# A change to a kernel

A Trainium2 kernel in Tile for eight cores. Each change is traced through the code before it is run; then its result is given, and at the end why.

## The inputs

From the reference program:

~~~python
kernel_name = 'mk_audio_tower_d1_tok_audfeat2048_r4_b63ad5'
~~~

The reference program's inputs, by name, type and shape, before any split over the cores:

~~~text
x: bfloat16 [128, 375, 64]
L0_tok_W: bfloat16 [1024, 512]
L0_tok_b: bfloat16 [512]
L0_tok_g1: bfloat16 [1024]
L0_tok_b1: bfloat16 [1024]
L0_tok_g2: bfloat16 [512]
L0_tok_b2: bfloat16 [512]
L0_attn_Wq: bfloat16 [512, 16, 128]
L0_attn_Wk: bfloat16 [512, 4, 128]
L0_attn_Wv: bfloat16 [512, 4, 128]
L0_attn_Wo: bfloat16 [2048, 512]
L0_ffn_gate_w: bfloat16 [512, 8]
L0_ffn_w1: bfloat16 [8, 512, 448]
L0_ffn_w2: bfloat16 [8, 448, 512]
L0_ffn_w3: bfloat16 [8, 512, 448]
L0_ffn_sw1: bfloat16 [512, 448]
L0_ffn_sw2: bfloat16 [448, 512]
L0_ffn_sw3: bfloat16 [512, 448]
L0_ffn_expert_bias: bfloat16 [8]
~~~

## The kernel

This version passes the check below.

~~~python
from concourse import mybir
import concourse.bass as bass
from concourse.masks import make_identity
from concourse.replica_groups import get_cc_xor_peer_info
F32 = mybir.dt.float32
F32R = mybir.dt.float32r
BF = mybir.dt.bfloat16
ACT = mybir.ActivationFunctionType
ALU = mybir.AluOpType
AX = mybir.AxisListType
NB = 16
NP = 23
NT = NB * NP
TS = [(0, 128), (128, 128), (256, 112)]
H, G, D = 16, 4, 128
E, HID = 8, 448
KB = 1024
EW = 3584 + 2048
def input_shard_spec():
    return {"x": (("core_a", "core_b", "hbm"), None, None)}
def kernel(tc, ins, outs):
    nc = tc.nc
    out = outs[0]
    x = ins["x"]
    with tc.sbuf_pool(name="wexp", bufs=1) as o1, tc.sbuf_pool(name="ovB", bufs=1) as ob, \
         tc.sbuf_pool(name="ovC", bufs=1) as oc, \
         tc.sbuf_pool(name="wts", bufs=1) as wp, tc.sbuf_pool(name="act", bufs=1) as ap, \
         tc.sbuf_pool(name="tmp", bufs=2) as tp:
        nc.scalar.preload_act_table_set("natural_log_exp_and_others")
        xt = [o1.tile([128, 1024], BF, name=f"xt{i}", offset=2 * KB * i) for i in range(3)]
        wtok = o1.tile([128, 8, 512], BF, name="wtok", offset=6 * KB)
        wr = o1.tile([128, 8, 512], F32R, name="wr", offset=14 * KB)
        xT = o1.tile([128, 8, NT], F32R, name="xT", offset=30 * KB)
        def load_x(q, i, row, b0, nb, p0, np_):
            src = x[b0:b0 + nb, p0 * 16:(p0 + np_) * 16, :].rearrange("b (p i) f -> b p (i f)", i=16)
            dst = xt[i][row:row + nb * np_, :]
            if nb == 1:
                q.dma_start(out=dst, in_=src[0])
            else:
                q.dma_start(out=dst.rearrange("(b p) f -> b p f", p=np_), in_=src)
        vecs = wp.tile([16, 128], BF, name="vecs")
        brow = wp.tile([1, 512], BF, name="brow")
        pieces = []
        for b in range(NB):
            t0 = b * NP
            while t0 < (b + 1) * NP:
                i = t0 // 128
                t1 = min((b + 1) * NP, (i + 1) * 128)
                pieces.append((i, t0 - i * 128, b, 1, t0 - b * NP, t1 - t0))
                t0 = t1
        nc.sync.dma_start(out=vecs[0:8, :], in_=ins["L0_tok_g1"].rearrange("(k p) -> k p", p=128))
        nc.scalar.dma_start(out=vecs[8:16, :], in_=ins["L0_tok_b1"].rearrange("(k p) -> k p", p=128))
        for j, pc in enumerate(pieces):
            load_x((nc.sync, nc.scalar)[j % 2] if j < 10 else nc.gpsimd, *pc)
        wsrc = ins["L0_tok_W"].rearrange("(k p) h -> p k h", p=128)
        qs = [nc.sync, nc.scalar]
        for j in range(4):
            qs[j % 2].dma_start(out=wtok[:, 2 * j:2 * j + 2, :], in_=wsrc[:, 2 * j:2 * j + 2, :])
        nc.scalar.dma_start(out=brow[:], in_=ins["L0_tok_b"].rearrange("(o h) -> o h", o=1))
        bc = o1.tile([128, 2, 512], BF, name="bc", offset=42 * KB)
        for j, nm in enumerate(["L0_tok_g2", "L0_tok_b2"]):
            nc.gpsimd.dma_start(out=bc[:, j, :], in_=ins[nm][:].partition_broadcast(128))
        ebias = wp.tile([128, 8], BF, name="ebias")
        nc.gpsimd.dma_start(out=ebias[:], in_=ins["L0_ffn_expert_bias"][:].partition_broadcast(128))
        wk = ob.tile([128, 4, 512], BF, name="wk", offset=0)
        nc.sync.dma_start(out=wk[:], in_=ins["L0_attn_Wk"].rearrange("(k p) h d -> p k (h d)", p=128))
        wv = ob.tile([128, 4, 512], BF, name="wv", offset=4 * KB)
        nc.sync.dma_start(out=wv[:], in_=ins["L0_attn_Wv"].rearrange("(k p) h d -> p k (h d)", p=128))
        wq = [oc.tile([128, 4, 512], BF, name=f"wq{g}", offset=4 * g * KB) for g in range(G)]
        qsrc = ins["L0_attn_Wq"].rearrange("(k p) h d -> p k (h d)", p=128)
        for g in range(G):
            nc.sync.dma_start(out=wq[g][:], in_=qsrc[:, :, g * 512:(g + 1) * 512])
        wo = [ob.tile([128, 4, 512], BF, name=f"wo{g}", offset=(8 + 4 * g) * KB) for g in range(G)]
        osrc = ins["L0_attn_Wo"].rearrange("(h p) c -> p h c", p=128)
        for g in range(G):
            nc.sync.dma_start(out=wo[g][:], in_=osrc[:, 4 * g:4 * g + 4, :])
        wg = wp.tile([128, 4, 8], BF, name="wg")
        nc.sync.dma_start(out=wg[:], in_=ins["L0_ffn_gate_w"].rearrange("(k p) e -> p k e", p=128))
        def load_ffn(t, s1, s3, s2):
            a = t[:, 0:3584].rearrange("p (k c) -> p k c", k=4)
            c = t[:, 3584:EW].rearrange("p (k c) -> p k c", k=4)
            s1 = s1.rearrange("(k p) h -> p k h", p=128)
            s3 = s3.rearrange("(k p) h -> p k h", p=128)
            nc.sync.dma_start(out=a[:, :, 0:384], in_=s1[:, :, 0:384])
            nc.sync.dma_start(out=a[:, :, 512:896], in_=s3[:, :, 0:384])
            nc.sync.dma_start(out=a[:, :, 384:448], in_=s3[:, :, 384:448])
            nc.sync.dma_start(out=a[:, :, 448:512], in_=s1[:, :, 384:448])
            nc.sync.dma_start(out=c[:, 0:3, :], in_=s2[0:384, :].rearrange("(k p) c -> p k c", p=128))
            nc.sync.dma_start(out=c[0:64, 3, :], in_=s2[384:448, :])
        wsh = wp.tile([128, EW], BF, name="wsh")
        load_ffn(wsh[:], ins["L0_ffn_sw1"], ins["L0_ffn_sw3"], ins["L0_ffn_sw2"])
        ident = wp.tile([128, 128], BF, name="ident")
        make_identity(nc, ident[:])
        identF = wp.tile([128, 128], F32, name="identF")
        nc.gpsimd.tensor_copy(identF[:], ident[:])
        ones = wp.tile([128, 128], BF, name="ones")
        nc.vector.memset(ones[:], 1.0)
        eps6 = wp.tile([128, 1], F32, name="eps6")
        nc.vector.memset(eps6[:], 1e-6)
        eps5 = wp.tile([128, 1], F32, name="eps5")
        nc.vector.memset(eps5[:], 1e-5)
        lnsc = wp.tile([128, 1], F32, name="lnsc")
        nc.vector.memset(lnsc[:], -0.5 * 4.852030263919617)
        iota8 = wp.tile([128, 3, 8], F32, name="iota8")
        nc.gpsimd.iota(iota8[:], pattern=[[0, 3], [1, 8]], base=0, channel_multiplier=0,
                       allow_small_or_imprecise_dtypes=True)
        wgr = wp.tile([128, 4, 8], F32R, name="wgr")
        def rstd_of(var, eps, P, nm):
            r = tp.tile([128, 1], F32, name="rs_" + nm, tag="rstd", bufs=6)
            nc.scalar.activation(r[:P], var, ACT.Ln, bias=eps[:P])
            nc.scalar.activation(r[:P], r[:P], ACT.Exp, scale=-0.5)
            return r
        def stats(src_chunks, P):
            nch = len(src_chunks)
            st = tp.tile([128, nch, 6], F32, name="st", tag=f"st{nch}", bufs=3)
            for j, s in enumerate(src_chunks):
                nc.vector.bn_stats(st[:P, j, :], s)
            mv = tp.tile([128, 2], F32, name="mv", tag="mv", bufs=6)
            nc.vector.bn_aggr(mv[:P], st[:P])
            return mv
        def neg_mean_rstd(mv, r, P):
            nb = tp.tile([128, 1], F32, name="nb", tag="nb", bufs=4)
            nc.vector.tensor_scalar(nb[:P], mv[:P, 0:1], r[:P], -1.0, ALU.mult, ALU.mult)
            return nb
        h1 = [ap.tile([128, 512], F32, name=f"h1_{i}") for i in range(3)]
        OC = 16 * KB
        xqT = oc.tile([128, 4, NT], BF, name="xqT", offset=OC)
        xqP = oc.tile([128, 4, NB, 32], BF, name="xqP", offset=OC + 3 * KB)
        kT = oc.tile([128, G, NT], BF, name="kT", offset=OC + 7 * KB)
        vt = oc.tile([128, 4, 512], BF, name="vt", offset=OC + 10 * KB)
        prob = [oc.tile([92, NB, 32], BF, name=f"prob{g}", offset=OC + (14 + g) * KB) for g in range(G)]
        oT = oc.tile([128, H, NT], BF, name="oT", offset=OC + 18 * KB)
        for g in range(G):
            nc.gpsimd.memset(prob[g][:], 0.0)
        nc.gpsimd.memset(xqP[:], 0.0)
        gb = wp.tile([128, 16], F32, name="gb")
        gbr = wp.tile([128, 8, 2], F32R, name="gbr")
        pick1 = wp.tile([1, 2], BF, name="pick1")
        nc.vector.memset(pick1[:], 0.0)
        nc.vector.memset(pick1[:, 1:2], 1.0)
        cs = o1.tile([2, 512], F32R, name="cs", offset=47 * KB)
        with tc.psum_pool(name="ps1", bufs=1) as pp:
            pv_ = pp.tile([128, 16], BF, name="pvec", tag="sm", bufs=2)
            nc.tensor.transpose(pv_[:], vecs[:], ident[0:16, 0:16])
            nc.vector.tensor_copy(gb[:], pv_[:])
            nc.vector.tensor_copy(gbr[:], pv_[:].rearrange("p (t k) -> p k t", t=2))
            mx_, ep_ = [], []
            for i, (t0, P) in enumerate(TS):
                for q in range(2):
                    ptr = pp.tile([128, 4, 128], BF, name="ptr", tag="tr", bufs=3)
                    for k in range(4):
                        nc.tensor.transpose(ptr[:, k, :P], xt[i][:P, (4 * q + k) * 128:(4 * q + k + 1) * 128], ident[:P, :P])
                    for k in range(4):
                        kk = 4 * q + k
                        if k % 2:
                            nc.scalar.activation(xT[:, kk, t0:t0 + P], ptr[:, k, :P], ACT.Copy, scale=gb[:, kk:kk + 1])
                        else:
                            nc.vector.tensor_scalar_mul(xT[:, kk, t0:t0 + P], ptr[:, k, :P], gb[:, kk:kk + 1])
                mv = stats([xt[i][:P, 0:512], xt[i][:P, 512:1024]], P)
                ms = tp.tile([128, 2], F32, name="ms", tag="ms", bufs=3)
                nc.vector.tensor_scalar_mul(ms[:P, 0:1], mv[:P, 0:1], -1.0)
                nc.scalar.activation(ms[:P, 1:2], mv[:P, 1:2], ACT.Ln, bias=eps6[:P])
                nc.scalar.activation(ms[:P, 1:2], ms[:P, 1:2], ACT.Exp, scale=0.5)
                epb = tp.tile([128, 1], F32, name="epb", tag="epb", bufs=3)
                nc.vector.tensor_scalar(epb[:P], mv[:P, 1:2], 1e-6, 1e-6, ALU.add, ALU.mult)
                ep_.append(epb)
                pm = pp.tile([2, 128], F32, name="pm", tag="sm", bufs=2)
                nc.tensor.transpose(pm[:, :P], ms[:P, :], identF[:P, :P])
                al = tp.tile([2, 128], F32R, name="al", tag="al", bufs=3)
                nc.vector.tensor_copy(al[:, :P], pm[:, :P])
                mx_.append(al)
            for k in range(8):
                if k % 2:
                    nc.scalar.copy(wr[:, k, :], wtok[:, k, :])
                else:
                    nc.vector.tensor_copy(wr[:, k, :], wtok[:, k, :])
            pcs = pp.tile([2, 512], F32, name="pcs", tag="sm", bufs=2)
            pw = []
            for i, (t0, P) in enumerate(TS):
                ps = pp.tile([128, 512], F32, name="ps", tag="mm", bufs=3)
                for k in range(8):
                    if i == 0:
                        nc.tensor.matmul(pcs[:], gbr[:, k, :], wr[:, k, :], start=(k == 0), stop=False)
                    nc.tensor.matmul(ps[:P], xT[:, k, t0:t0 + P], wr[:, k, :], start=(k == 0), stop=False)
                if i == 0:
                    nc.tensor.matmul(pcs[:], pick1[:], brow[:], start=False, stop=True)
                    nc.scalar.copy(cs[:], pcs[:])
                pw.append(ps)
            for i, (t0, P) in enumerate(TS):
                nc.tensor.matmul(pw[i][:P], mx_[i][:, :P], cs[:], start=False, stop=True)
            hs, rs, ms = [], [], []
            for i, (t0, P) in enumerate(TS):
                mv = stats([pw[i][:P]], P)
                r = tp.tile([128, 1], F32, name="rs_b", tag="rstd", bufs=6)
                nc.scalar.activation(r[:P], mv[:P, 1:2], ACT.Ln, bias=ep_[i][:P])
                nc.scalar.activation(r[:P], r[:P], ACT.Exp, scale=-0.5)
                hh = o1.tile([128, 512], F32, name=f"hh{i}", offset=(51 + 2 * i) * KB)
                nc.vector.scalar_tensor_tensor(hh[:P], pw[i][:P], mv[:P, 0:1], bc[:P, 0, :], ALU.subtract, ALU.mult)
                nc.vector.scalar_tensor_tensor(h1[i][:P], hh[:P], r[:P], bc[:P, 1, :], ALU.mult, ALU.add)
                mv = stats([h1[i][:P]], P)
                r = rstd_of(mv[:P, 1:2], eps5, P, "c")
                nb = neg_mean_rstd(mv, r, P)
                xq = o1.tile([128, 512], BF, name=f"xq{i}", offset=(57 + i) * KB)
                nc.scalar.activation(xq[:P], h1[i][:P], ACT.Identity, bias=nb[:P], scale=r[:P])
                pt2 = pp.tile([128, 4, 128], BF, name="pt2", tag="tr", bufs=3)
                for k in range(4):
                    nc.tensor.transpose(pt2[:, k, :P], xq[:P, k * 128:(k + 1) * 128], ident[:P, :P])
                nc.scalar.copy(xqT[:, :, t0:t0 + P], pt2[:, :, :P])
        h2 = h1
        xfT = oc.tile([128, 4, NT], BF, name="xfT", offset=0)
        xfR = oc.tile([128, 4, NT], F32R, name="xfR", offset=3 * KB)
        with tc.psum_pool(name="ps2", bufs=1) as pp:
            def mm_bank():
                return pp.tile([128, 512], F32, name="mmb", tag="mm", bufs=4)
            nc.vector.tensor_copy(xqP[:, :, :, 0:NP], xqT[:].rearrange("p k (b t) -> p k b t", t=NP))
            ks = []
            for g in range(G):
                pk = mm_bank()
                for k in range(4):
                    nc.tensor.matmul(pk[:, :NT], wk[:, k, g * 128:(g + 1) * 128], xqT[:, k, :NT],
                                     start=(k == 0), stop=(k == 3))
                kr = o1.tile([128, NT], BF, name=f"kr{g}", offset=60 * KB + g * 736)
                nc.vector.tensor_copy(kr[:], pk[:, :NT])
                ksq = o1.tile([128, NT], BF, name=f"ksq{g}", offset=63 * KB + g * 736)
                nc.scalar.activation(ksq[:], pk[:, :NT], ACT.Square)
                ks.append((kr, ksq))
            wx = o1.tile([128, E, EW], BF, name="wx", offset=0)
            for e in (6, 7, 0, 1, 2, 3, 4, 5):
                load_ffn(wx[:, e, :], ins["L0_ffn_w1"][e], ins["L0_ffn_w3"][e], ins["L0_ffn_w2"][e])
            def emit_k2(g):
                kr, ksq = ks[g]
                pks = pp.tile([128, 512], F32, name="pks", tag="S", bufs=1)
                nc.tensor.matmul(pks[:, :NT], ones[:], ksq[:], start=True, stop=True)
                rk = tp.tile([128, NT], F32, name="rk", tag="rk", bufs=2)
                nc.scalar.activation(rk[:], pks[:, :NT], ACT.Ln, bias=eps6[:], scale=1.0 / 128)
                nc.scalar.activation(rk[:], rk[:], ACT.Exp, scale=-0.5)
                nc.vector.tensor_mul(kT[:, g, :], kr[:], rk[:])
            def emit_v(bb):
                pvv = mm_bank()
                for k in range(4):
                    nc.tensor.matmul(pvv[:], xqP[:, k, 4 * bb:4 * bb + 4, :], wv[:, k, :], start=(k == 0), stop=(k == 3))
                nc.scalar.copy(vt[:, bb, :], pvv[:])
            st_ = {}
            def emit_q(g):
                qT = tp.tile([128, NB, 4, NP], BF, name="qT", tag="qT")
                qsq = tp.tile([128, NB, 4, NP], BF, name="qsq", tag="qsq")
                for hh_ in range(4):
                    pq = mm_bank()
                    for k in range(4):
                        nc.tensor.matmul(pq[:, :NT], wq[g][:, k, hh_ * 128:(hh_ + 1) * 128], xqT[:, k, :NT],
                                         start=(k == 0), stop=(k == 3))
                    pqv = pq[:, :NT].rearrange("p (b t) -> p b t", t=NP)
                    if hh_ % 2 == 0:
                        nc.vector.tensor_copy(qT[:, :, hh_, :], pqv)
                    else:
                        nc.scalar.copy(qT[:, :, hh_, :], pqv)
                nc.vector.tensor_mul(qsq[:], qT[:], qT[:])
                st_["q", g] = (qT, qsq)
            def emit_s(g):
                qT, qsq = st_["q", g]
                pS = pp.tile([92, 512], F32, name="pS", tag="S", bufs=1)
                S = pS[:, 0:NT].rearrange("p (b t) -> p b t", t=NP)
                pr = pS[:, NT:NT + NB]
                for b in range(NB):
                    nc.tensor.matmul(S[:, b, :], qT[:, b], kT[:, g, b * NP:(b + 1) * NP],
                                     start=True, stop=True)
                for b in range(NB):
                    nc.tensor.matmul(pr[:, b:b + 1], qsq[:, b], ones[:, 0:1], start=True, stop=True)
                rq = tp.tile([92, NB], F32, name="rq", tag="rq")
                nc.scalar.activation(rq[:], pr, ACT.Ln, bias=eps6[:92], scale=1.0 / 128)
                nc.scalar.activation(rq[:], rq[:], ACT.Exp, bias=lnsc[:92], scale=-0.5)
                mx = tp.tile([92, NB], F32, name="mx", tag="mx")
                nc.vector.reduce_max(mx[:], S, axis=AX.X)
                sc = tp.tile([92, NB, NP], F32, name="sc", tag="sc")
                nc.vector.tensor_sub(sc[:], S, mx[:].unsqueeze(2).to_broadcast([92, NB, NP]))
                nc.vector.tensor_mul(sc[:], sc[:], rq[:].unsqueeze(2).to_broadcast([92, NB, NP]))
                nc.scalar.activation(sc[:], sc[:], ACT.Exp)
                st_["s", g] = sc
            def emit_p(g):
                sc = st_["s", g]
                sm = tp.tile([92, NB], F32, name="sm", tag="sm")
                nc.vector.reduce_sum(sm[:], sc[:], axis=AX.X)
                nc.vector.reciprocal(sm[:], sm[:])
                nc.vector.tensor_mul(prob[g][:, :, 0:NP], sc[:], sm[:].unsqueeze(2).to_broadcast([92, NB, NP]))
            def emit_t(g):
                pT = pp.tile([128, 4, 92], BF, name="pT", tag="mm", bufs=4)
                for bb in range(4):
                    nc.tensor.transpose(pT[:, bb, :], prob[g][:, 4 * bb:4 * bb + 4, :], ident[:92, :92])
                PT = tp.tile([128, 4, 92], BF, name="PT", tag="PT")
                nc.vector.tensor_copy(PT[:], pT[:])
                st_["t", g] = PT
            def emit_pv(g):
                PT = st_["t", g]
                for j in range(4):
                    po = mm_bank()
                    for bb in range(4):
                        nc.tensor.matmul(po[:, bb * 92:(bb + 1) * 92],
                                         vt[32 * j:32 * j + NP, bb, g * 128:(g + 1) * 128],
                                         PT[32 * j:32 * j + NP, bb, :], start=True, stop=True)
                    dst = oT[:, 4 * g:4 * g + 4, :].rearrange("p h (bb j t) -> p j bb h t", j=4, t=NP)[:, j]
                    src = po[:, :NT].rearrange("p (bb h t) -> p bb h t", h=4, t=NP)
                    if j % 2:
                        nc.scalar.copy(dst, src)
                    else:
                        nc.vector.tensor_copy(dst, src)
            pso = [pp.tile([128, 512], F32, name=f"pso{i}", tag=f"wo{i}", bufs=1) for i in range(3)]
            def emit_wo(g, i):
                t0, P = TS[i]
                for h in range(4 * g, 4 * g + 4):
                    nc.tensor.matmul(pso[i][:P], oT[:, h, t0:t0 + P], wo[g][:, h % 4, :], start=(h == 0), stop=(h == H - 1))
            emit_k2(0)
            emit_q(0)
            emit_k2(1)
            emit_v(0)
            emit_v(1)
            emit_k2(2)
            emit_v(2)
            emit_v(3)
            emit_k2(3)
            emit_s(0)
            emit_q(1)
            emit_p(0)
            emit_s(1)
            emit_t(0)
            emit_q(2)
            emit_pv(0)
            emit_p(1)
            emit_s(2)
            emit_t(1)
            emit_q(3)
            emit_pv(1)
            emit_p(2)
            emit_s(3)
            emit_t(2)
            for i in range(3):
                emit_wo(0, i)
            emit_pv(2)
            emit_p(3)
            for i in range(3):
                emit_wo(1, i)
            emit_t(3)
            for i in range(2):
                emit_wo(2, i)
            emit_pv(3)
            emit_wo(2, 2)
            xfs = []
            for i, (t0, P) in enumerate(TS):
                emit_wo(3, i)
            for i, (t0, P) in enumerate(TS):
                nc.vector.tensor_add(h2[i][:P], pso[i][:P], h1[i][:P])
                mv = stats([h2[i][:P]], P)
                r = rstd_of(mv[:P, 1:2], eps5, P, "d")
                xf = tp.tile([128, 512], F32, name="xf", tag="hh", bufs=2)
                nc.vector.tensor_scalar(xf[:P], h2[i][:P], mv[:P, 0:1], r[:P], ALU.subtract, ALU.mult)
                pt2 = mm_bank()
                p4 = pt2[:].rearrange("p (k t) -> p k t", k=4)
                for k in range(4):
                    nc.tensor.transpose(p4[:, k, :P], xf[:P, k * 128:(k + 1) * 128], identF[:P, :P])
                nc.vector.tensor_copy(xfT[:, :, t0:t0 + P], p4[:, :, :P])
                nc.scalar.copy(xfR[:, :, t0:t0 + P], p4[:, :, :P])
        scT = oc.tile([8, NT], BF, name="scT", offset=9 * KB)
        nc.vector.tensor_copy(wgr[:], wg[:])
        sel = oc.tile([8, 8, 128], BF, name="sel", offset=10 * KB)
        nc.vector.tensor_copy(sel[:], ident[0:8, 0:8].unsqueeze(2).to_broadcast([8, 8, 128]))
        lg = ap.tile([128, 3, 8], F32, name="lg")
        nc.vector.memset(lg[:], 0.0)
        wsc = ap.tile([128, 3, 8], BF, name="wsc")
        mine = oc.tile([128, 3, 512], BF, name="mine", offset=12 * KB)
        nc.gpsimd.memset(mine[96:128, 2, :], 0.0)
        every = ob.tile([128, 8, 3, 512], BF, name="every", offset=0)
        hT = oc.tile([128, 9, 4, NT], BF, name="hT", offset=OC)
        with tc.psum_pool(name="ps4", bufs=1) as pp:
            def ffn_in(e, src, c0, c1):
                n = c1 - c0
                wt = wsh[:] if e < 0 else wx[:, e, :]
                a = wt[:, 0:3584].rearrange("p (k c) -> p k c", k=4)
                hv = hT[:, e + 1]
                for m in range(4):
                    pa = pp.tile([128, 512], F32, name="pa", tag="mm", bufs=5)
                    sl = tp.tile([128, NT], BF, name="sl", tag="sl", bufs=3)
                    if m < 3:
                        pg = pp.tile([128, 512], F32, name="pg", tag="mm", bufs=5)
                        for w, pw in ((0, pa), (1, pg)):
                            for k in range(4):
                                nc.tensor.matmul(pw[:, :n], a[:, k, w * 512 + m * 128:w * 512 + (m + 1) * 128], src[:, k, c0:c1],
                                                 start=(k == 0), stop=(k == 3))
                        nc.scalar.activation(sl[:, :n], pa[:, :n], ACT.Silu)
                        nc.vector.tensor_mul(hv[:, m, c0:c1], sl[:, :n], pg[:, :n])
                    else:
                        for k in range(4):
                            nc.tensor.matmul(pa[:, :n], a[:, k, 384:512], src[:, k, c0:c1],
                                             start=(k == 0), stop=(k == 3))
                        nc.scalar.activation(sl[0:64, :n], pa[64:128, :n], ACT.Silu)
                        nc.vector.tensor_mul(hv[0:64, m, c0:c1], sl[0:64, :n], pa[0:64, :n])
            pl = pp.tile([128, 3, 8], F32, name="pl", tag="pl")
            for i, (t0, P) in enumerate(TS):
                for k in range(4):
                    nc.tensor.matmul(pl[:P, i, :], xfR[:, k, t0:t0 + P], wgr[:, k, :], start=(k == 0), stop=(k == 3))
                nc.vector.tensor_copy(lg[:P, i, :], pl[:P, i, :])
                if i == 1:
                    ffn_in(-1, xfT, 0, 256)
            ffn_in(-1, xfT, 256, NT)
            def sm_tile(nm, w=8):
                return tp.tile([128, 3, w], F32, name=nm, tag=nm, bufs=1)
            def b8(t):
                return t[:].to_broadcast([128, 3, 8])
            nm = sm_tile("nm", 1)
            nc.vector.tensor_reduce(nm[:], lg[:], axis=AX.X, op=ALU.max)
            se = sm_tile("se")
            nc.vector.tensor_sub(se[:], lg[:], b8(nm))
            nc.scalar.activation(se[:], se[:], ACT.Exp)
            ssum = sm_tile("ssum", 1)
            nc.vector.reduce_sum(ssum[:], se[:], axis=AX.X)
            nc.vector.reciprocal(ssum[:], ssum[:])
            nc.vector.tensor_mul(se[:], se[:], b8(ssum))
            sb_ = sm_tile("sb_")
            nc.vector.tensor_add(sb_[:], se[:], ebias[:].unsqueeze(1).to_broadcast([128, 3, 8]))
            picks = []
            for rnd in range(2):
                m = sm_tile(f"m{rnd}", 1)
                nc.vector.tensor_reduce(m[:], sb_[:], axis=AX.X, op=ALU.max)
                eq = sm_tile(f"eq{rnd}")
                nc.vector.tensor_tensor(eq[:], sb_[:], b8(m), ALU.is_lt)
                nc.vector.scalar_tensor_tensor(eq[:], eq[:], 16.0, iota8[:], ALU.mult, ALU.add)
                ix = sm_tile(f"ix{rnd}", 1)
                nc.vector.tensor_reduce(ix[:], eq[:], axis=AX.X, op=ALU.min)
                oh = sm_tile(f"oh{rnd}")
                nc.vector.tensor_tensor(oh[:], iota8[:], b8(ix), ALU.is_equal)
                picks.append(oh)
                if rnd == 0:
                    nc.vector.scalar_tensor_tensor(sb_[:], oh[:], -1e30, sb_[:], ALU.mult, ALU.add)
            msk = sm_tile("msk")
            nc.vector.tensor_add(msk[:], picks[0][:], picks[1][:])
            nc.vector.tensor_mul(wsc[:], se[:], msk[:])
            pst = pp.tile([8, 3, 128], BF, name="pst", tag="pl")
            for i, (t0, P) in enumerate(TS):
                nc.tensor.transpose(pst[:, i, :P], wsc[:P, i, :], ident[:P, :P])
                nc.vector.tensor_copy(scT[:, t0:t0 + P], pst[:, i, :P])
            for e in range(E):
                src = tp.tile([128, 4, NT], BF, name="xs", tag="qT")
                pb = pp.tile([128, 512], F32, name="pb", tag="mm", bufs=5)
                nc.tensor.matmul(pb[:, :NT], sel[:, e, :], scT[:], start=True, stop=True)
                nc.vector.tensor_tensor(src[:], xfT[:], pb[:, :NT].unsqueeze(1).to_broadcast([128, 4, NT]), ALU.mult)
                ffn_in(e, src, 0, NT)
            for i, (t0, P) in enumerate(TS):
                py = pp.tile([128, 512], F32, name="py", tag="py", bufs=2)
                for e in range(-1, E):
                    wt = wsh[:] if e < 0 else wx[:, e, :]
                    c = wt[:, 3584:EW].rearrange("p (k c) -> p k c", k=4)
                    for k in range(4):
                        hi = 64 if k == 3 else 128
                        nc.tensor.matmul(py[:P], hT[0:hi, e + 1, k, t0:t0 + P], c[0:hi, k, :],
                                         start=(e < 0 and k == 0), stop=(e == E - 1 and k == 3))
                nc.vector.tensor_add(mine[:P, i, :], py[:P], h2[i][:P])
        of = out.rearrange("(r b) p c -> r (b p) c", r=8)
        with tc.collective(replica_groups=[list(range(8))], shared_outs=[every[:]], sems=3) as cc:
            for arm in tc.SwitchCoreId([mybir.EngineType.Pool]):
                rank = arm.logical % 8
                if rank != 0:
                    info = get_cc_xor_peer_info(arm.logical, rank, node_id_4=arm.node_id_4)
                    for i, (t0, P) in enumerate(TS):
                        cc.remote_dma(every[:, rank, i, :], mine[:, i, :], remote_sem=cc.sems[i],
                                      pid=info.peer_pid, routing_id=info.peer_routing_id,
                                      dma_engine_mask=info.peer_dma_mask)
                else:
                    cc.wait_entry_barrier(synchronizes=[every[:]])
                    need = sum(bin(get_cc_xor_peer_info(arm.logical + r, r, node_id_4=arm.node_id_4).peer_dma_mask).count("1")
                               for r in range(1, 8))
                    for i, (t0, P) in enumerate(TS):
                        nc.gpsimd.dma_start(out=of[0, t0:t0 + P, :], in_=mine[:P, i, :])
                        cc.wait_inc(cc.sems[i], need, acquire=[every[:, :, i, :]])
                        nc.gpsimd.dma_start(out=of[1:8, t0:t0 + P, :].rearrange("r p c -> p r c"), in_=every[:P, 1:8, i, :])
~~~

## The check

Each version is built for the chip and then run in the instruction-level simulator with its race detector on. The run must end, and the outputs must be finite and agree with the reference within bounds. A version can fail by a data race, a semaphore race, a deadlock, NaN or inf, wrong values, a read of memory that it has not written, or a refusal by the build. The simulator fills memory that was never written with NaN and refuses most reads of bytes that still belong to an earlier tile. Tile gives a tile its slot at its first write; tiles of one tag take their slots in the order in which the code first writes them, while other ready work may be reordered; a deadlock over slots is found when the kernel is built. The race detector takes semaphore waits and drains, with what follows from them, as order. Queue order serves between TensorE's matmuls and transposes, except in the row-tile case below; on another engine it does not order a compute instruction's write after an earlier compute instruction's read, whatever the distance. It also counts as data races, when nothing orders them, two engines on one PSUM bank and 32-partition quadrant, reads included; two matmuls from different row tiles of one tiling mode into one bank and quadrant; and two Pool instructions in which different Q7 cores both read or both write the same 16 partitions, the cores being counted from each operand's start partition. A wait on an engine's compute instruction covers its earlier compute instructions. Most reads of SBUF or PSUM bytes last written under another tensor's name are refused, padding included.

## Change 1, to the kernel above

~~~diff
--- before.py
+++ after.py
@@ -4,6 +4,8 @@
 from concourse.replica_groups import get_cc_xor_peer_info
 F32 = mybir.dt.float32
 F32R = mybir.dt.float32r
+I32 = mybir.dt.int32
+ET = mybir.EngineType
 BF = mybir.dt.bfloat16
 ACT = mybir.ActivationFunctionType
 ALU = mybir.AluOpType
@@ -105,6 +107,16 @@
         nc.gpsimd.iota(iota8[:], pattern=[[0, 3], [1, 8]], base=0, channel_multiplier=0,
                        allow_small_or_imprecise_dtypes=True)
         wgr = wp.tile([128, 4, 8], F32R, name="wgr")
+        tri = wp.tile([128, 128], BF, name="tri")
+        nc.gpsimd.memset(tri[:], 1.0)
+        nc.gpsimd.affine_select(tri[:], tri[:], pattern=[[1, 128]], compare_op=ALU.is_gt, fill=0.0, base=0,
+                                channel_multiplier=-1)
+        ones8 = wp.tile([128, 8], F32, name="ones8")
+        nc.vector.memset(ones8[:], 1.0)
+        slotid = wp.tile([128, 6], F32, name="slotid")
+        nc.gpsimd.iota(slotid[:], pattern=[[128, 6]], base=0, channel_multiplier=1, allow_small_or_imprecise_dtypes=True)
+        rsel = wp.tile([2, 2, 128], F32, name="rsel")
+        nc.vector.tensor_copy(rsel[:], identF[0:2, 0:2].unsqueeze(2).to_broadcast([2, 2, 128]))
         def rstd_of(var, eps, P, nm):
             r = tp.tile([128, 1], F32, name="rs_" + nm, tag="rstd", bufs=6)
             nc.scalar.activation(r[:P], var, ACT.Ln, bias=eps[:P])
@@ -128,10 +140,8 @@
         xqP = oc.tile([128, 4, NB, 32], BF, name="xqP", offset=OC + 3 * KB)
         kT = oc.tile([128, G, NT], BF, name="kT", offset=OC + 7 * KB)
         vt = oc.tile([128, 4, 512], BF, name="vt", offset=OC + 10 * KB)
-        prob = [oc.tile([92, NB, 32], BF, name=f"prob{g}", offset=OC + (14 + g) * KB) for g in range(G)]
-        oT = oc.tile([128, H, NT], BF, name="oT", offset=OC + 18 * KB)
-        for g in range(G):
-            nc.gpsimd.memset(prob[g][:], 0.0)
+        PB = 55 * KB
+        oT = oc.tile([128, H, NT], BF, name="oT", offset=OC + 14 * KB)
         nc.gpsimd.memset(xqP[:], 0.0)
         gb = wp.tile([128, 16], F32, name="gb")
         gbr = wp.tile([128, 8, 2], F32R, name="gbr")
@@ -208,6 +218,7 @@
                 nc.scalar.copy(xqT[:, :, t0:t0 + P], pt2[:, :, :P])
         h2 = h1
         xfT = oc.tile([128, 4, NT], BF, name="xfT", offset=0)
+        xfB = oc.tile([128, 3, 512], BF, name="xfB", offset=9 * KB)
         xfR = oc.tile([128, 4, NT], F32R, name="xfR", offset=3 * KB)
         with tc.psum_pool(name="ps2", bufs=1) as pp:
             def mm_bank():
@@ -224,9 +235,16 @@
                 ksq = o1.tile([128, NT], BF, name=f"ksq{g}", offset=63 * KB + g * 736)
                 nc.scalar.activation(ksq[:], pk[:, :NT], ACT.Square)
                 ks.append((kr, ksq))
-            wx = o1.tile([128, E, EW], BF, name="wx", offset=0)
-            for e in (6, 7, 0, 1, 2, 3, 4, 5):
-                load_ffn(wx[:, e, :], ins["L0_ffn_w1"][e], ins["L0_ffn_w3"][e], ins["L0_ffn_w2"][e])
+            prob = [o1.tile([92, NB, 32], BF, name=f"prob{g}", offset=PB + g * KB) for g in range(G)]
+            for g in range(G):
+                nc.gpsimd.memset(prob[g][:], 0.0)
+            wx = {}
+            def load_expert(e):
+                wx[e] = o1.tile([128, EW], BF, name=f"wx{e}", offset=11 * e * KB)
+                nc.gpsimd.memset(wx[e][64:128, EW - 512:EW], 0.0)
+                load_ffn(wx[e][:], ins["L0_ffn_w1"][e], ins["L0_ffn_w3"][e], ins["L0_ffn_w2"][e])
+            for e in (6, 7, 0, 1, 2, 3, 4):
+                load_expert(e)
             def emit_k2(g):
                 kr, ksq = ks[g]
                 pks = pp.tile([128, 512], F32, name="pks", tag="S", bufs=1)
@@ -303,6 +321,7 @@
                         nc.scalar.copy(dst, src)
                     else:
                         nc.vector.tensor_copy(dst, src)
+            nc.gpsimd.memset(xfB[96:128, 2, :], 0.0)
             pso = [pp.tile([128, 512], F32, name=f"pso{i}", tag=f"wo{i}", bufs=1) for i in range(3)]
             def emit_wo(g, i):
                 t0, P = TS[i]
@@ -352,54 +371,71 @@
                 r = rstd_of(mv[:P, 1:2], eps5, P, "d")
                 xf = tp.tile([128, 512], F32, name="xf", tag="hh", bufs=2)
                 nc.vector.tensor_scalar(xf[:P], h2[i][:P], mv[:P, 0:1], r[:P], ALU.subtract, ALU.mult)
+                nc.gpsimd.tensor_copy(xfB[:P, i, :], xf[:P])
                 pt2 = mm_bank()
                 p4 = pt2[:].rearrange("p (k t) -> p k t", k=4)
                 for k in range(4):
                     nc.tensor.transpose(p4[:, k, :P], xf[:P, k * 128:(k + 1) * 128], identF[:P, :P])
                 nc.vector.tensor_copy(xfT[:, :, t0:t0 + P], p4[:, :, :P])
                 nc.scalar.copy(xfR[:, :, t0:t0 + P], p4[:, :, :P])
-        scT = oc.tile([8, NT], BF, name="scT", offset=9 * KB)
+        load_expert(5)
         nc.vector.tensor_copy(wgr[:], wg[:])
-        sel = oc.tile([8, 8, 128], BF, name="sel", offset=10 * KB)
-        nc.vector.tensor_copy(sel[:], ident[0:8, 0:8].unsqueeze(2).to_broadcast([8, 8, 128]))
         lg = ap.tile([128, 3, 8], F32, name="lg")
         nc.vector.memset(lg[:], 0.0)
-        wsc = ap.tile([128, 3, 8], BF, name="wsc")
         mine = oc.tile([128, 3, 512], BF, name="mine", offset=12 * KB)
         nc.gpsimd.memset(mine[96:128, 2, :], 0.0)
         every = ob.tile([128, 8, 3, 512], BF, name="every", offset=0)
-        hT = oc.tile([128, 9, 4, NT], BF, name="hT", offset=OC)
+        s12b = oc.tile([128, 2, NT], F32, name="s12b", offset=3 * KB)
+        iota1 = oc.tile([128, NT], F32, name="iota1", offset=6 * KB)
+        hS = oc.tile([128, 4, NT], BF, name="hS", offset=OC)
+        slF = [oc.tile([128, 4, NT], BF, name=f"slF{i}", offset=OC + (3 + 3 * i) * KB) for i in range(2)]
+        bbF = [oc.tile([128, 4, NT], BF, name=f"bbF{i}", offset=OC + (9 + 3 * i) * KB) for i in range(2)]
+        yTc = oc.tile([128, 4, 2 * NT + NT], BF, name="yTc", offset=OC + 15 * KB)
         with tc.psum_pool(name="ps4", bufs=1) as pp:
-            def ffn_in(e, src, c0, c1):
+            def mm_bank():
+                return pp.tile([128, 512], F32, name="mmc", tag="mm", bufs=5)
+            for t in slF + bbF:
+                nc.gpsimd.memset(t[:], 0.0)
+            nc.gpsimd.iota(iota1[:], pattern=[[1, NT]], base=1, channel_multiplier=0, allow_small_or_imprecise_dtypes=True)
+            ytb = [pp.tile([128, 512], F32, name=f"ytb{i}") for i in range(2)]
+            for t in ytb:
+                nc.vector.memset(t[:], 0.0)
+            def shared_in(c0, c1):
                 n = c1 - c0
-                wt = wsh[:] if e < 0 else wx[:, e, :]
-                a = wt[:, 0:3584].rearrange("p (k c) -> p k c", k=4)
-                hv = hT[:, e + 1]
+                a = wsh[:, 0:3584].rearrange("p (k c) -> p k c", k=4)
                 for m in range(4):
-                    pa = pp.tile([128, 512], F32, name="pa", tag="mm", bufs=5)
-                    sl = tp.tile([128, NT], BF, name="sl", tag="sl", bufs=3)
+                    pa = mm_bank()
+                    sl = slF[m % 2]
                     if m < 3:
-                        pg = pp.tile([128, 512], F32, name="pg", tag="mm", bufs=5)
+                        pg = mm_bank()
                         for w, pw in ((0, pa), (1, pg)):
                             for k in range(4):
-                                nc.tensor.matmul(pw[:, :n], a[:, k, w * 512 + m * 128:w * 512 + (m + 1) * 128], src[:, k, c0:c1],
+                                nc.tensor.matmul(pw[:, :n], a[:, k, w * 512 + m * 128:w * 512 + (m + 1) * 128], xfT[:, k, c0:c1],
                                                  start=(k == 0), stop=(k == 3))
-                        nc.scalar.activation(sl[:, :n], pa[:, :n], ACT.Silu)
-                        nc.vector.tensor_mul(hv[:, m, c0:c1], sl[:, :n], pg[:, :n])
+                        nc.scalar.activation(sl[:, m, c0:c1], pa[:, :n], ACT.Silu)
+                        nc.vector.tensor_mul(hS[:, m, c0:c1], sl[:, m, c0:c1], pg[:, :n])
                     else:
                         for k in range(4):
-                            nc.tensor.matmul(pa[:, :n], a[:, k, 384:512], src[:, k, c0:c1],
+                            nc.tensor.matmul(pa[:, :n], a[:, k, 384:512], xfT[:, k, c0:c1],
                                              start=(k == 0), stop=(k == 3))
-                        nc.scalar.activation(sl[0:64, :n], pa[64:128, :n], ACT.Silu)
-                        nc.vector.tensor_mul(hv[0:64, m, c0:c1], sl[0:64, :n], pa[0:64, :n])
+                        nc.scalar.activation(sl[0:64, m, c0:c1], pa[64:128, :n], ACT.Silu)
+                        nc.vector.tensor_mul(hS[0:64, m, c0:c1], sl[0:64, m, c0:c1], pa[0:64, :n])
+            def shared_out(i):
+                t0, P = TS[i]
+                c = wsh[:, 3584:EW].rearrange("p (k c) -> p k c", k=4)
+                py = mm_bank()
+                for k in range(4):
+                    hi = 64 if k == 3 else 128
+                    nc.tensor.matmul(py[:P], hS[0:hi, k, t0:t0 + P], c[0:hi, k, :], start=(k == 0), stop=(k == 3))
+                nc.vector.tensor_add(h2[i][:P], py[:P], h2[i][:P])
             pl = pp.tile([128, 3, 8], F32, name="pl", tag="pl")
             for i, (t0, P) in enumerate(TS):
                 for k in range(4):
                     nc.tensor.matmul(pl[:P, i, :], xfR[:, k, t0:t0 + P], wgr[:, k, :], start=(k == 0), stop=(k == 3))
                 nc.vector.tensor_copy(lg[:P, i, :], pl[:P, i, :])
                 if i == 1:
-                    ffn_in(-1, xfT, 0, 256)
-            ffn_in(-1, xfT, 256, NT)
+                    shared_in(0, 256)
+            shared_in(256, NT)
             def sm_tile(nm, w=8):
                 return tp.tile([128, 3, w], F32, name=nm, tag=nm, bufs=1)
             def b8(t):
@@ -429,28 +465,144 @@
                 picks.append(oh)
                 if rnd == 0:
                     nc.vector.scalar_tensor_tensor(sb_[:], oh[:], -1e30, sb_[:], ALU.mult, ALU.add)
-            msk = sm_tile("msk")
+            msk = tp.tile([128, 3, 8], BF, name="msk", tag="msk", bufs=1)
             nc.vector.tensor_add(msk[:], picks[0][:], picks[1][:])
-            nc.vector.tensor_mul(wsc[:], se[:], msk[:])
-            pst = pp.tile([8, 3, 128], BF, name="pst", tag="pl")
-            for i, (t0, P) in enumerate(TS):
-                nc.tensor.transpose(pst[:, i, :P], wsc[:P, i, :], ident[:P, :P])
-                nc.vector.tensor_copy(scT[:, t0:t0 + P], pst[:, i, :P])
+            for i in range(3):
+                shared_out(i)
+            pos = pp.tile([128, 4, 8], F32, name="pos", tag="pl")
+            for i, (t0, P) in enumerate(TS):
+                nc.tensor.matmul(pos[:, 3, :], ones[:P, :], msk[:P, i, :], start=(i == 0), stop=(i == 2))
+            for i, (t0, P) in enumerate(TS):
+                for j in range(i + 1):
+                    Pj = TS[j][1]
+                    lt = tri if i == j else ones
+                    nc.tensor.matmul(pos[:P, i, :], lt[:Pj, :P], msk[:Pj, j, :], start=(j == 0), stop=(j == i))
+            cnt = tp.tile([128, 8], F32, name="cnt", tag="cnt", bufs=1)
+            nc.vector.tensor_copy(cnt[:], pos[:, 3, :])
+            ci = tp.tile([128, 16], I32, name="ci", tag="ci", bufs=1)
+            nc.vector.tensor_scalar(ci[:, 0:8], cnt[:], 1.0, None, ALU.max)
+            tpos = sm_tile("tpos")
+            nc.vector.memset(tpos[:], 0.0)
+            for i, (t0, P) in enumerate(TS):
+                nc.vector.scalar_tensor_tensor(tpos[:P, i, :], pos[:P, i, :], 1.0, msk[:P, i, :], ALU.add, ALU.mult)
+            base = tp.tile([128, 8], F32, name="base", tag="base", bufs=1)
+            nc.vector.tensor_tensor_scan(base[:], ones8[:], cnt[:], 0.0, ALU.mult, ALU.add)
+            nc.vector.tensor_sub(base[:], base[:], cnt[:])
+            nc.vector.tensor_copy(ci[:, 8:16], base[:])
+            ok = "counts of one core's 368 tokens"
+            _, nv = nc.values_load_multi_w_load_instructions(
+                ci[0:1, 0:8], engines=(ET.PE, ET.Activation, ET.DVE), min_val=1, max_val=NT,
+                skip_runtime_bounds_check_because=ok)
+            _, bv = nc.values_load_multi_w_load_instructions(
+                ci[0:1, 8:16], engines=(ET.Activation,), min_val=0, max_val=2 * NT,
+                skip_runtime_bounds_check_because=ok)
             for e in range(E):
-                src = tp.tile([128, 4, NT], BF, name="xs", tag="qT")
-                pb = pp.tile([128, 512], F32, name="pb", tag="mm", bufs=5)
-                nc.tensor.matmul(pb[:, :NT], sel[:, e, :], scT[:], start=True, stop=True)
-                nc.vector.tensor_tensor(src[:], xfT[:], pb[:, :NT].unsqueeze(1).to_broadcast([128, 4, NT]), ALU.mult)
-                ffn_in(e, src, 0, NT)
-            for i, (t0, P) in enumerate(TS):
-                py = pp.tile([128, 512], F32, name="py", tag="py", bufs=2)
-                for e in range(-1, E):
-                    wt = wsh[:] if e < 0 else wx[:, e, :]
-                    c = wt[:, 3584:EW].rearrange("p (k c) -> p k c", k=4)
+                for eng in (nc.tensor, nc.scalar, nc.vector):
+                    eng.move_shape([eng.shape_register(e)], [[(1, nv[e])]])
+            def dyn(eng, a, e):
+                return a.shape_from_register(eng.shape_register(e))
+            Ps, xss, hts = {}, {}, {}
+            def emit_P(e):
+                Pe = tp.tile([128, 3, NT], BF, name="Pe", tag="hh", bufs=2)
+                for i, (t0, P) in enumerate(TS):
+                    nc.vector.tensor_scalar(dyn(nc.vector, Pe[:, i, :], e), dyn(nc.vector, iota1[:], e),
+                                            tpos[:, i, e:e + 1], se[:, i, e:e + 1], ALU.is_equal, ALU.mult)
+                Ps[e] = Pe
+            def emit_gather(e):
+                Pe = Ps[e]
+                xs = tp.tile([128, 4, NT], BF, name="xs", tag="qT")
+                for c in range(4):
+                    pgx = mm_bank()
+                    for i, (t0, P) in enumerate(TS):
+                        nc.tensor.matmul(dyn(nc.tensor, pgx[:, :NT], e), xfB[:, i, c * 128:(c + 1) * 128],
+                                         dyn(nc.tensor, Pe[:, i, :], e), start=(i == 0), stop=(i == 2))
+                    nc.scalar.activation(dyn(nc.scalar, xs[:, c, :], e), dyn(nc.scalar, pgx[:, :NT], e), ACT.Copy)
+                xss[e] = xs
+            def emit_in(e):
+                xs = xss[e]
+                a = wx[e][:, 0:3584].rearrange("p (k c) -> p k c", k=4)
+                sl, bb = slF[e % 2], bbF[e % 2]
+                for m in range(4):
+                    pa = mm_bank()
+                    cols = [(pa, m * 128)]
+                    if m < 3:
+                        pg = mm_bank()
+                        cols.append((pg, 512 + m * 128))
+                    for pw, c0 in cols:
+                        for k in range(4):
+                            nc.tensor.matmul(dyn(nc.tensor, pw[:, :NT], e), a[:, k, c0:c0 + 128],
+                                             dyn(nc.tensor, xs[:, k, :], e), start=(k == 0), stop=(k == 3))
+                    if m < 3:
+                        nc.scalar.activation(dyn(nc.scalar, sl[:, m, :], e), dyn(nc.scalar, pa[:, :NT], e), ACT.Silu)
+                        nc.vector.tensor_copy(dyn(nc.vector, bb[:, m, :], e), dyn(nc.vector, pg[:, :NT], e))
+                    else:
+                        nc.scalar.activation(dyn(nc.scalar, sl[0:64, m, :], e), dyn(nc.scalar, pa[64:128, :NT], e), ACT.Silu)
+                        nc.vector.tensor_copy(dyn(nc.vector, bb[0:64, m, :], e), dyn(nc.vector, pa[0:64, :NT], e))
+                ht = tp.tile([128, 4, NT], BF, name="ht", tag="qsq")
+                nc.vector.tensor_mul(ht[:], sl[:], bb[:])
+                hts[e] = ht
+            def emit_out(e):
+                ht = hts[e]
+                c2 = wx[e][:, 3584:EW].rearrange("p (k c) -> p k c", k=4)
+                for c in range(4):
+                    yb = ytb[c % 2]
                     for k in range(4):
-                        hi = 64 if k == 3 else 128
-                        nc.tensor.matmul(py[:P], hT[0:hi, e + 1, k, t0:t0 + P], c[0:hi, k, :],
-                                         start=(e < 0 and k == 0), stop=(e == E - 1 and k == 3))
+                        nc.tensor.matmul(dyn(nc.tensor, yb[:, :NT], e), c2[:, k, c * 128:(c + 1) * 128],
+                                         dyn(nc.tensor, ht[:, k, :], e), start=(k == 0), stop=(k == 3))
+                    nc.scalar.copy(yTc[:, c, bass.ds(bv[e], NT)], yb[:, :NT])
+            emit_P(0)
+            emit_P(1)
+            emit_gather(0)
+            emit_gather(1)
+            sa = sm_tile("sa")
+            nc.vector.memset(sa[:], 0.0)
+            for i, (t0, P) in enumerate(TS):
+                nc.vector.tensor_add(sa[:P, i, :], pos[:P, i, :], base[:P])
+            s12 = tp.tile([128, 2, 3], F32, name="s12", tag="s12", bufs=1)
+            for r in range(2):
+                nc.vector.tensor_mul(picks[r][:], picks[r][:], sa[:])
+                nc.vector.reduce_sum(s12[:, r, :], picks[r][:], axis=AX.X)
+            psT = pp.tile([2, NT], F32, name="psT", tag="pl")
+            for i, (t0, P) in enumerate(TS):
+                nc.tensor.transpose(psT[:, t0:t0 + P], s12[:P, :, i], identF[:P, :P])
+            s12T = tp.tile([2, NT], F32, name="s12T", tag="sc")
+            nc.vector.tensor_copy(s12T[:], psT[:])
+            for r in range(2):
+                pb = mm_bank()
+                nc.tensor.matmul(pb[:, :NT], rsel[:, r, :], s12T[:], start=True, stop=True)
+                nc.vector.tensor_copy(s12b[:, r, :], pb[:, :NT])
+            PT = []
+            for s_ in range(6):
+                t1 = tp.tile([128, NT], BF, name="t1", tag="PTa", bufs=2)
+                nc.gpsimd.tensor_scalar(t1[:], s12b[:, 0, :], slotid[:, s_:s_ + 1], None, ALU.is_equal)
+                t2 = tp.tile([128, NT], BF, name="t2", tag="PTb", bufs=6)
+                nc.gpsimd.tensor_scalar(t2[:], s12b[:, 1, :], slotid[:, s_:s_ + 1], None, ALU.is_equal)
+                nc.gpsimd.tensor_add(t2[:], t2[:], t1[:])
+                PT.append(t2)
+            for e in range(E):
+                emit_in(e)
+                if e >= 1:
+                    emit_out(e - 1)
+                if e + 2 < E:
+                    emit_P(e + 2)
+                    emit_gather(e + 2)
+            emit_out(E - 1)
+            ysl = oc.tile([128, 6, 512], BF, name="ysl", offset=0)
+            SW = [128] * 5 + [2 * NT - 640]
+            for s_ in range(6):
+                w = SW[s_]
+                pt = pp.tile([128, 512], BF, name="pty", tag="mm", bufs=5)
+                for c in range(4):
+                    nc.tensor.transpose(pt[:w, c * 128:(c + 1) * 128], yTc[:, c, s_ * 128:s_ * 128 + w], ident[:])
+                if s_ % 2:
+                    nc.scalar.copy(ysl[:w, s_, :], pt[:w])
+                else:
+                    nc.vector.tensor_copy(ysl[:w, s_, :], pt[:w])
+            for i, (t0, P) in enumerate(TS):
+                py = mm_bank()
+                for s_ in range(6):
+                    w = SW[s_]
+                    nc.tensor.matmul(py[:P], PT[s_][:w, t0:t0 + P], ysl[:w, s_, :], start=(s_ == 0), stop=(s_ == 5))
                 nc.vector.tensor_add(mine[:P, i, :], py[:P], h2[i][:P])
         of = out.rearrange("(r b) p c -> r (b p) c", r=8)
         with tc.collective(replica_groups=[list(range(8))], shared_outs=[every[:]], sems=3) as cc:
~~~

### Trace

1. Diff, hunk by hunk.
 - Constants: I32 and ET, plus `tri`, `ones8`, `slotid`, `rsel` in `wp`.
 - `prob` moves from `oc` to `o1` at 55 KB, and `oT` to OC+14 KB.
 - `xfB` is added in `oc` at 9 KB, with a Pool memset of partitions 96:128 and Pool copies.
 - `wx` becomes eight tiles at 11*e KB. Each gets a Pool memset of partitions 64:128, and expert 5 is loaded late.
 - `scT`, `sel`, `wsc`, `hT` go. `s12b`, `iota1`, `hS`, `slF`, `bbF`, `yTc`, `ysl` come.
 - ps4: tag mm (5 banks), `ytb0/1`, tag pl.
 - The dense expert loop becomes counts, shape registers, gather, FFN and scatter. The collective is unchanged.

2. Space in bytes, 32-byte padding.
 - o1 90112, ob 24576, oc 42496 (oT: 30720+11776).
 - wp: wsh 11264, brow 1024, rsel 1024, identF 512, the rest 1664, giving 15488.
 - ap: 6144+96 = 6240.
 - tp: statistics 992, al 1536, rk 2944, qT and qsq 11776, rq and mx 256, sc 2944, sm 128, PT 1472, hh 2*2208 = 4416, router tiles 768, new small tiles 416, PTa 1472, PTb 4416, giving 33536.
 - Total 212448, against about 208 KiB. It fits by a few hundred bytes, if the builder reserves nothing more.
 - PSUM in ps4: 5+2+1 = 8 banks.

3. Overlays in `o1`. wx4 covers 44 to 55 KB (cs, hh0, hh1, all finished in ps1). wx5 covers 55 to 66 KB (hh2, xq, prob, kr, ksq). `load_expert(5)` stands after emit_t(3), the last reader of prob[3]. wx6 starts at 66 KB and ksq ends at 65.875 KB, so wx6 and wx7 lie on bytes no earlier tile used. No stale read is found.

4. Overlays in `oc`. xfB at 9 to 12 KB covers wq2. Its memset is written before emit_q(2), but emit_q(2) needs nothing from xfB, so the first write simply waits for the release. s12b (3 to 5.875 KB) and iota1 (from 6 KB) wait for xfR. ysl (0 to 6 KB) follows the readers of xfT and s12b. No slot cycle appears.

5. Routing arithmetic.
 - `affine_select` keeps j-p > 0, so `tri` gives an exclusive prefix, and `(pos+1)*msk` gives 1..n or 0. iota1 starts at 1, so unselected rows match nothing.
 - The scan gives inclusive sums and subtracting cnt gives base. The eight counts sum to 736.
 - With n=0 the width is 1 and column 0 is zero. The next expert overwrites it, or it lands at 736, past the last column read.
 - Tile 2 rows 112..127: lg, tpos and sa are zeroed and xfB is zeroed there. Values close.

6. Unwritten bytes.
 - `nc.scalar.copy(yTc[:, c, bass.ds(bv[e], NT)], yb[:, :NT])` reads the whole width; `nc.vector.memset(t[:], 0.0)` covers the columns the matmul skips.
 - ht reads all of sl and bb, both memset. Rows 64..127 at m=3 stay zero, and the wx memset makes the matching c2 rows zero.
 - Expert 7 writes base7..base7+368, where base7 = 736-n7. Columns 0..735 are therefore all written, and the highest end is 1104, yTc's width.

7. Slots by trips. For e=0, in(0) frees xs0, then P(2) and gather(2) take the slots. For e=1, in(1) writes ht1 and out(0) frees ht0. For e=2, in(2) takes it. For e=7, out(6) and then out(7). Pe has two slots and gather(e) frees each before P(e+2). PTb has six for six t2. pl, pos and psT follow one another. No deadlock.

8. Operands and banks. PSUM is read only by ACT and DVE; Pool reads xf, s12b and slotid, all in SBUF. In m=3, ACT reads pa[64:128] and DVE pa[0:64], in different quadrants. The shape-register and register-load helpers are not printed, so nothing rests on them.

9. Pool neighbours. The check counts as a race two Pool instructions in which different Q7 cores write the same 16 partitions, cores counted from the operand's start. `nc.gpsimd.memset(wx[e][64:128, EW-512:EW], 0.0)` starts at 64, so core 0 writes 64..79 and core 3 writes 112..127. `nc.gpsimd.memset(prob[g][:], 0.0)` starts at 0, so core 4 writes 64..79. `nc.gpsimd.memset(xqP[:], 0.0)` uses cores 4..7 on 64..127. Question: is there a wait between them?

10. The bytes are disjoint: wx6's memset touches 76..77 KB and prob 55..59 KB. Dependencies through tile accesses give no edge. wx6 and wx7 also wait for no release (step 3). Wherever Pool runs them, a start-0 memset stands beside them: prob[3] just before in code order, or xqP if they are moved earlier. The GPSIMD page of the Trainium skill says consecutive Pool instructions are no barrier between the cores, because a core starts the next one when its own share is done.

11. prob waits for the DVE reader of hh2 and the TensorE readers of xq, and none of these waits for a wx memset. If prob runs first, no tile access or release makes wx6 wait. The wx0 memset waits on PE, DVE and ACT work of ps1, which is not work after the prob memsets. The suspicion stays open for at least the wx6 and wx7 pair.

12. In the version before, the only off-zero Pool write was `mine[96:128]`. It waits for wq3's readers on TensorE, which come after matmuls on xqP and so after the Pool memsets. That pair is ordered, so it gives no evidence for step 10.

13. xfB: memset at 96 (cores 0, 1), then copy i=2 from 0 (core 6 on 96..111). xf has two slots, so DVE's third xf waits for Pool's copy 0, which covers the memset, and copy 2 waits for that DVE write. Copy 2 is ordered; copies 0 and 1, which also write 96..127 from start 0, have no such chain. wx5's memset beside the xfB copies and the slF memsets has the same shape as step 10; its waits are on the readers of prob, kr and ksq, not on the last xfB copy.

14. Weighing. Values, slots, space and unwritten bytes close, with a thin space margin. The fault met first is the Pool pair: wx6's memset from partition 64 beside a memset from partition 0, with no tile access or release that orders them either way. It counts if the detector applies its Q7 rule to different bytes, as the reads in that rule suggest, and if the builder adds no wait of its own. The forecast is a data race on Pool.

Verdict before the run: it fails with a data race (chance of passing: 42 in 100).

### Result

The version passed the check.

## Why change 1 passed

A near version was refused by the build:

~~~text
AssertionError: this matmul with shape_from_register operands is refused. Verified on hardware, with 128 partitions in rhs and in out at tile_position (0, 0): bf16 without a perf_mode; fp8 DoubleRow / DoubleRowSwInterleave without is_transpose. Got perf_mode=None, rhs dtype bfloat16, 112 partitions in rhs and 128 in out at (0, 0), is_transpose=false on TRN2
~~~

From that version to this one (the hunks that bear on the fault; 5 others are left out):

~~~diff
--- before.py
+++ after.py
@@ -238,7 +236,14 @@
                 nc.scalar.activation(ksq[:], pk[:, :NT], ACT.Square)
                 ks.append((kr, ksq))
-            wx = o1.tile([128, E, EW], BF, name="wx", offset=0)
-            for e in (6, 7, 0, 1, 2, 3, 4, 5):
-                load_ffn(wx[:, e, :], ins["L0_ffn_w1"][e], ins["L0_ffn_w3"][e], ins["L0_ffn_w2"][e])
+            prob = [o1.tile([92, NB, 32], BF, name=f"prob{g}", offset=PB + g * KB) for g in range(G)]
+            for g in range(G):
+                nc.gpsimd.memset(prob[g][:], 0.0)
+            wx = {}
+            def load_expert(e):
+                wx[e] = o1.tile([128, EW], BF, name=f"wx{e}", offset=11 * e * KB)
+                nc.gpsimd.memset(wx[e][64:128, EW - 512:EW], 0.0)
+                load_ffn(wx[e][:], ins["L0_ffn_w1"][e], ins["L0_ffn_w3"][e], ins["L0_ffn_w2"][e])
+            for e in (6, 7, 0, 1, 2, 3, 4):
+                load_expert(e)
             def emit_k2(g):
                 kr, ksq = ks[g]
@@ -317,4 +322,5 @@
                     else:
                         nc.vector.tensor_copy(dst, src)
+            nc.gpsimd.memset(xfB[96:128, 2, :], 0.0)
             pso = [pp.tile([128, 512], F32, name=f"pso{i}", tag=f"wo{i}", bufs=1) for i in range(3)]
             def emit_wo(g, i):
@@ -500,6 +506,6 @@
                 Pe = tp.tile([128, 3, NT], BF, name="Pe", tag="hh", bufs=2)
                 for i, (t0, P) in enumerate(TS):
-                    nc.vector.tensor_scalar(dyn(nc.vector, Pe[:P, i, :], e), dyn(nc.vector, iota1[:P], e),
-                                            tpos[:P, i, e:e + 1], se[:P, i, e:e + 1], ALU.is_equal, ALU.mult)
+                    nc.vector.tensor_scalar(dyn(nc.vector, Pe[:, i, :], e), dyn(nc.vector, iota1[:], e),
+                                            tpos[:, i, e:e + 1], se[:, i, e:e + 1], ALU.is_equal, ALU.mult)
                 Ps[e] = Pe
             def emit_gather(e):
@@ -509,11 +515,11 @@
                     pgx = mm_bank()
                     for i, (t0, P) in enumerate(TS):
-                        nc.tensor.matmul(dyn(nc.tensor, pgx[:, :NT], e), xfB[:P, i, c * 128:(c + 1) * 128],
-                                         dyn(nc.tensor, Pe[:P, i, :], e), start=(i == 0), stop=(i == 2))
-                    nc.scalar.copy(dyn(nc.scalar, xs[:, c, :], e), dyn(nc.scalar, pgx[:, :NT], e))
+                        nc.tensor.matmul(dyn(nc.tensor, pgx[:, :NT], e), xfB[:, i, c * 128:(c + 1) * 128],
+                                         dyn(nc.tensor, Pe[:, i, :], e), start=(i == 0), stop=(i == 2))
+                    nc.scalar.activation(dyn(nc.scalar, xs[:, c, :], e), dyn(nc.scalar, pgx[:, :NT], e), ACT.Copy)
                 xss[e] = xs
             def emit_in(e):
                 xs = xss[e]
-                a = wx[:, e, 0:3584].rearrange("p (k c) -> p k c", k=4)
+                a = wx[e][:, 0:3584].rearrange("p (k c) -> p k c", k=4)
                 sl, bb = slF[e % 2], bbF[e % 2]
                 for m in range(4):
@@ -538,11 +544,10 @@
             def emit_out(e):
                 ht = hts[e]
-                c2 = wx[:, e, 3584:EW].rearrange("p (k c) -> p k c", k=4)
+                c2 = wx[e][:, 3584:EW].rearrange("p (k c) -> p k c", k=4)
                 for c in range(4):
                     yb = ytb[c % 2]
                     for k in range(4):
-                        hi = 64 if k == 3 else 128
-                        nc.tensor.matmul(dyn(nc.tensor, yb[:, :NT], e), c2[0:hi, k, c * 128:(c + 1) * 128],
-                                         dyn(nc.tensor, ht[0:hi, k, :], e), start=(k == 0), stop=(k == 3))
+                        nc.tensor.matmul(dyn(nc.tensor, yb[:, :NT], e), c2[:, k, c * 128:(c + 1) * 128],
+                                         dyn(nc.tensor, ht[:, k, :], e), start=(k == 0), stop=(k == 3))
                     nc.scalar.copy(yTc[:, c, bass.ds(bv[e], NT)], yb[:, :NT])
             emit_P(0)
~~~

The place that could break most easily is the register-shaped matmuls. The near version's message states the rule: bf16 without a perf_mode is accepted with 128 partitions in rhs and in out at (0, 0). It got 112 in rhs, which is `Pe[:P, i, :]` at i = 2, where P = 112.

Here the gather uses `xfB[:, i, ...]` against `dyn(nc.tensor, Pe[:, i, :], e)`. `emit_out` takes `c2[:, k, ...]` and `ht[:, k, :]` instead of `0:hi`; its 64 rows at k = 3 would break the same rule (not run). `emit_in` already uses 128.

The widened rows must then be finite and add nothing. In tile 2, rows 112..127 of `xfB` are zeroed by `nc.gpsimd.memset(xfB[96:128, 2, :], 0.0)` before the copy refills 96..111. `tpos` and `lg` are zero there, so `is_equal` against `iota1`, which starts at 1, gives 0 times a finite `se`.

At k = 3, rows 64..127 of `ht` are products of the zeroed `slF` and `bbF`. The matching weights are zeroed by `nc.gpsimd.memset(wx[e][64:128, EW - 512:EW], 0.0)`, without which `emit_out` would read bytes last written under earlier tiles for experts 0 to 5, and never-written bytes for experts 6 and 7, which the check refuses (not run).

On a chip. No chip run of this version is shown, and a pass in the simulator leaves that open.

The trace in hindsight. The forecast in step 14 went wrong. Step 9 set `nc.gpsimd.memset(wx[e][64:128, EW-512:EW], 0.0)` beside the `prob` and `xqP` memsets, where different Q7 cores write the same 16 partitions, and asked for a wait between them. Step 10 itself found the bytes disjoint, 76..77 KB against 55..59 KB. Both instructions only write, and two writes by different Q7 cores to the same 16 partitions are what the check's words name. The Trainium skill's GPSIMD page puts the hazard at a Pool instruction reading what another core wrote just before.

Step 14 named the doubt about disjoint bytes and still forecast a race. The run reported none; whether byte overlap or an unseen wait settles it for the detector is not shown.

Step 8 passed over the real risk. It said that nothing rests on the unprinted helpers and never counted the partitions of the register-shaped matmuls: 128 in rhs and out throughout. Step 6 did close the zeros in `ht` and the weights, and step 5 those in `tpos` and `xfB`.

To carry over. When matmuls are given register shapes, count the partitions of rhs and out in each, then find who writes finite, neutral values into every row that the full width adds. For two Pool writes split differently over the cores, note whether any bytes meet and look for a wait between them; disjoint bytes alone do not clear the pair under the check's words, and where the order is not printed the race stays open.
